# A change to a kernel

A Trainium2 kernel in raw Bass. Each change is traced through the code before it is run; then its result is given, and at the end why.

## The inputs

From the reference program:

~~~python
kernel_name = 'mk_seq_postln_d1_jaxref_r4_74fc23'
~~~

The reference program's inputs, by name, type and shape:

~~~text
L0_attn_x: float32 [8, 512, 512]
L0_attn_w_norm: float32 [512]
L0_attn_W_in: float32 [512, 2048]
L0_attn_conv_w: float32 [4, 1024]
L0_attn_conv_b: float32 [1024]
L0_attn_W_xp: float32 [1024, 160]
L0_attn_W_dt: float32 [128, 1024]
L0_attn_b_dt: float32 [1024]
L0_attn_A_log: float32 [1024, 16]
L0_attn_D: float32 [1024]
L0_attn_W_out: float32 [1024, 512]
L0_ffn_gate_w: float32 [8, 512]
L0_ffn_w1: float32 [8, 512, 352]
L0_ffn_w2: float32 [8, 352, 512]
L0_ffn_w3: float32 [8, 512, 352]
L0_ffn_sw1: float32 [512, 352]
L0_ffn_sw2: float32 [352, 512]
L0_ffn_sw3: float32 [512, 352]
~~~

## The kernel

This version passes the check below. Parts that the changes do not touch are left out, as marked.

~~~python
from contextlib import ExitStack
import concourse.bass as bass
from concourse import mybir
F32 = mybir.dt.float32
BF16 = mybir.dt.bfloat16
U32 = mybir.dt.uint32
ALU = mybir.AluOpType
ACT = mybir.ActivationFunctionType
P = 128
NB, L, DM = 8, 512, 512
DI, NS, RANK, TAPS = 1024, 16, 128, 4
KC = DM // P
BLK = DI // P
GB = BLK // 2
TT = L // P
EPS = 1e-5
GROUP_STEPS = NS
STEPS = 2 * GROUP_STEPS
SCANS = STEPS * GB
H_RING, DBU_RING, SOFTP_RING = 8, 4, 4
B_CHUNK = 1
B_LOADS = STEPS // B_CHUNK
FIRST_HALF = {
# ... lines 24 to 40 left out
SECOND_HALF = {
# ... lines 42 to 54 left out
    13: [("res", 3, 1), ("yt", 2, 1)],
    14: [("yt", 3, 1)],
}
JOBS_AT = {**FIRST_HALF, **{k + GROUP_STEPS: v for k, v in SECOND_HALF.items()}}
PER_SEQ = {"xt": TT, "u": BLK, "dt": 1, "bc": 1, "ct": 1, "delta": BLK, "res": BLK, "yt": BLK,
           "fin": BLK, "out": BLK}
_ORDER = [(kind, i) for k in sorted(JOBS_AT) for kind, i, _ in JOBS_AT[k] if kind not in ("dt", "bc")]
BANK_OF = {(kind.removesuffix("_begin"), i): n % 2 for n, (kind, i) in enumerate(_ORDER)}
SQUARE_AT, X_ROOT_AT, SCALE_AT = 2, 3, 4
SILU_U_AT = {15: 0, 19: 1}
SILU_RES_AT = {13: 0, 17: 1}
LOST_AT = {4: [(4, 0)], 6: [(5, 0)], 8: [(6, 0)], 10: [(7, 0)],
           23: [(0, 1)], 24: [(1, 1)], 25: [(2, 1)], 26: [(3, 1)]}
LN_AT = {6: [(4, 0), (5, 0)], 11: [(6, 0), (7, 0)], 26: [(0, 1), (1, 1)], 28: [(2, 1), (3, 1)]}
HOLD_AT = {7: [(4, 0), (5, 0)], 12: [(6, 0), (7, 0)], 27: [(0, 1), (1, 1)], 29: [(2, 1), (3, 1)]}
MADE_AT = {8: [(4, 0)], 9: [(5, 0)], 13: [(6, 0)], 14: [(7, 0)],
           28: [(0, 1)], 29: [(1, 1)], 30: [(2, 1)], 31: [(3, 1)]}
VARIANCE_AT, LN_ROOT_AT, SHIFT_AT, LAYERNORM_AT = 5, 6, 6, 8
NTOK = NB * L
NT = NTOK // P
E, TOPK, HID = 8, 2, 352
SCALE, NORM_EPS = 2.5, 1e-20
HC = [(lo, min(lo + P, HID)) for lo in range(0, HID, P)]
RING = 4
MOE_TILES = -(-(TOPK * NTOK // P + E - 1) // RING) * RING
LIST_ROWS = MOE_TILES * P
def jobs_at(step, first, last):
    return [(k, i, d) for k, i, d in JOBS_AT.get(step, []) if not (first and d < 0) and not (last and d > 0)]
def stages_at(table, step, last):
    return [(i, d) for i, d in table.get(step, []) if not (last and d > 0)]
def finished(jobs):
    return [job for job in jobs if not job[0].endswith("_begin")]
PROLOGUE = [(k, i, 1) for s in sorted(JOBS_AT) for k, i, d in JOBS_AT[s] if d > 0]
EPILOGUE = [(k, i, -1) for s in sorted(JOBS_AT) for k, i, d in JOBS_AT[s] if d < 0]
def snap(eng, v):
    return v if isinstance(v, int) else eng.snap(v)
def mamba(nc, t, counters):
    ctx = ExitStack()
    with ctx:
        def sb(name, shape, dt=F32):
            return ctx.enter_context(nc.sbuf_tensor(name, shape, dt))
        def sem(name):
            return counters.enter_context(nc.semaphore(name))
        w_in = sb("w_in", [P, KC, 2 * DI])
        w_xp = sb("w_xp", [P, BLK, RANK + 2 * NS])
        w_dt = sb("w_dt", [P, DI])
        w_out = sb("w_out", [P, BLK, DM])
# ... lines 102 to 107 left out
        ident = sb("ident", [P, P])
# ... lines 109 to 120 left out
        delta = sb("delta", [P, BLK, L])
# ... lines 122 to 134 left out
        ps = [ctx.enter_context(nc.psum_tensor(f"ps{i}", [P, 512], F32)) for i in range(8)]
        ht_ps, da_ps, job_ps = ps[0:4], ps[4:6], ps[6:8]
# ... lines 137 to 139 left out
        loaded = {n: sem(f"loaded_{n}") for n in big}
# ... lines 141 to 161 left out
        def sequences(eng, body):
            body(0, True, False)
            with eng.Fori(1, NB - 1) as b:
                body(b, False, False)
            body(NB - 1, False, True)
# ... lines 167 to 203 left out
            def body(b, first, last):
                for k in range(STEPS):
                    if k % B_CHUNK == 0:
                        c = k // B_CHUNK + 1
                        if c < B_LOADS:
                            load_b(b, c, first)
                        elif not last:
                            load_b(b + 1, 0, False)
                    if k == LAYERNORM_AT and not first:
                        store_x1(b - 1)
                    if k == 0 and not last:
                        load_x(b + 1)
                    if k == LAYERNORM_AT + 3:
                        load_re(b, first)
                    if k == 27 and not last:
                        store_b(b + 1)
# ... lines 220 to 223 left out
        def _(pool):
            pool.memset(ident[:], 0.0).then_inc(ident_zeroed, 1)
            pool.memset(minus_half[:], -0.5).then_inc(half_made, 1)
            pool.wait_ge(ident_zeroed, 1)
            pool.affine_select(out=ident[:], in_=ident[:], compare_op=ALU.not_equal, fill=1.0, base=0,
                               pattern=[[-1, P]], channel_multiplier=1).then_inc(ident_made, 1)
            pool.wait_ge(half_made, 1)
            def x_root(b):
                pool.wait_ge(x_meaned, TT * (b + 1))
                pool.tensor_tensor(x_rstd[:], x_sq[:], minus_half[:], ALU.pow).then_inc(x_rooted, 1)
            def make_lost(b, i):
                pool.wait_ge(back_made, BLK * b + i + 1)
                pool.tensor_tensor(softp[:, i % SOFTP_RING], softp[:, i % SOFTP_RING], du[:, i], ALU.subtract).then_inc(lost_made, 1)
                pool.wait_ge(lost_made, BLK * b + i + 1)
                pool.tensor_tensor(delta[:, i], delta[:, i], softp[:, i % SOFTP_RING], ALU.add).then_inc(lost_added, 1)
            def make_delta(b, i):
                pool.wait_ge(ln_held, BLK * b + i + 1)
                pool.tensor_tensor(delta[:, i], delta[:, i], softp[:, i % SOFTP_RING], ALU.add).then_inc(delta_made, 1)
            def make_du(b, i):
                pool.wait_ge(delta_made, BLK * b + i + 1)
                pool.wait_ge(u_made, 2 * b + i // GB + 1)
                pool.tensor_tensor(du[:, i], delta[:, i], u[:, i], ALU.mult).then_inc(du_made, 1)
            def ln_root(b):
                pool.wait_ge(ln_biased, b + 1)
                if not (isinstance(b, int) and b == 0):
                    pool.wait_ge(x1_made, TT * b)
                pool.tensor_tensor(ln_rstd[:], ln_var[:], minus_half[:], ALU.pow).then_inc(ln_rooted, 1)
            x_root(0)
            for i in range(GB):
                make_lost(0, i)
            for i in range(GB):
                make_delta(0, i)
                make_du(0, i)
            def body(b, first, last):
                for k in range(STEPS):
                    g, n = k // GROUP_STEPS, k % GROUP_STEPS
                    if k % B_CHUNK == 0:
                        c = k // B_CHUNK
                        pool.wait_ge(b_loaded[c % 2], 16 * (B_LOADS // 2 * b + c // 2 + 1))
                    if n == 0:
                        pool.wait_ge(du_made, BLK * b + GB * (g + 1))
                    for j in range(GB):
                        s = GB * k + j
                        if not (first and s < DBU_RING):
                            pool.wait_ge(scanned, SCANS * b + s - DBU_RING + 1)
                        pool.tensor_tensor(dbu[:, s % DBU_RING], du[:, g * GB + j],
                                           b_bc[:, (k // B_CHUNK) % 2, k % B_CHUNK], ALU.mult).then_inc(dbu_made, 1)
                    for i, d in stages_at(LOST_AT, k, last):
                        make_lost(b + d, i)
                    for i, d in stages_at(MADE_AT, k, last):
                        make_delta(b + d, i)
                        make_du(b + d, i)
                    if k == X_ROOT_AT and not last:
                        x_root(b + 1)
                    if k == LN_ROOT_AT and not first:
                        ln_root(b - 1)
            sequences(pool, body)
            ln_root(NB - 1)
        @block.scalar
        def _(act):
            act.wait_ge(small_loaded, 16 * len(small))
            act.activation(a_neg[:], a_neg[:], ACT.Exp).then_inc(a_exped, 1)
            def square(b, i):
# ... lines 287 to 294 left out
                act.wait_ge(x_squared, TT * b + i + 1)
                act.activation(x_sq[:, i:i + 1], x_sq[:, i:i + 1], ACT.Copy, scale=1.0 / DM, bias=EPS).then_inc(x_meaned, 1)
            def scale(b, i):
                act.wait_ge(x_rooted, b + 1)
                act.activation(x_in[:, i], x_in[:, i], ACT.Copy, scale=x_rstd[:, i:i + 1]).then_inc(x_scaled, 1)
            def silu_u(b, g):
                act.wait_ge(taken["u"], BLK * b + GB * (g + 1))
                act.activation(u[:, g * GB:(g + 1) * GB], u[:, g * GB:(g + 1) * GB], ACT.Silu).then_inc(u_made, 1)
            def silu_res(b, g):
                act.wait_ge(taken["res"], BLK * b + GB * (g + 1))
                act.activation(sres[:, g * GB:(g + 1) * GB], sres[:, g * GB:(g + 1) * GB], ACT.Silu).then_inc(res_made, 1)
            def consume(b0, jobs):
                for kind, i, d in finished(jobs):
                    b, bank, g = b0 + d, job_ps[BANK_OF[kind, i]], i // GB
                    started = isinstance(b, int) and b == 0
                    if kind in ("xt", "u", "dt", "bc", "delta", "res", "yt"):
                        act.wait_ge(filled[kind], PER_SEQ[kind] * b + i + 1)
                    if kind == "xt":
                        if not started:
                            act.wait_ge(filled["res"], BLK * b)
                            act.wait_ge(filled["u"], BLK * b)
                        act.activation(xn_t[:, :, i * P:(i + 1) * P], bank[:].rearrange("p (c t) -> p c t", c=KC), ACT.Copy).then_inc(taken["xt"], 1)
                    if kind == "u":
                        if not started:
                            act.wait_ge(du_made, BLK * (b - 1) + i + 1)
                            act.wait_ge(filled["yt"], BLK * (b - 1) + GB * (g + 1))
                            act.wait_ge(filled["bc"], b)
                        act.activation(u[:, i], bank[:], ACT.Identity, scale=conv_w[:, i, TAPS - 1:TAPS],
                                       bias=conv_b[:, i:i + 1]).then_inc(tap_made, 1)
                    if kind == "dt":
                        if not started:
                            act.wait_ge(filled["delta"], BLK * b)
                        act.activation(dt_r[:], bank[:], ACT.Copy).then_inc(taken["dt"], 1)
                    if kind == "bc":
                        if not started:
# ... lines 330 to 356 left out
            def take_ln(b, i):
                act.wait_ge(lost_added, BLK * b + i + 1)
                act.activation(softp[:, i % SOFTP_RING], du[:, i], ACT.Ln, bias=1.0).then_inc(ln_made, 1)
            def layernorm(b):
                act.wait_ge(shift_made, b + 1)
                for i in range(TT):
                    act.activation(acc[:, i], acc[:, i], ACT.Identity, scale=ln_rstd[:, i:i + 1],
                                   bias=ln_shift[:, i:i + 1]).then_inc(x1_made, 1)
            def decay(b, s, first):
                k, j = s // GB, s % GB
                g, n = k // GROUP_STEPS, k % GROUP_STEPS
                blk = g * GB + j
                if n == 0:
                    act.wait_ge(delta_made, BLK * b + blk + 1)
                if not (first and s < 2):
                    act.wait_ge(scanned, SCANS * b + s - 1)
                act.activation(da_ps[s % 2][:], delta[:, blk], ACT.Exp, scale=a_neg[:, blk, n:n + 1]).then_inc(da_made, 1)
            for i in range(TT):
                square(0, i)
            for i in range(TT):
                scale(0, i)
            for kind, i, d in PROLOGUE:
                consume(-1, [(kind, i, d)])
                if (kind, i) == ("u", BLK - 1):
                    silu_u(0, 0)
                    silu_u(0, 1)
                if (kind, i) == ("delta", GB - 1):
                    for ii in range(GB):
                        take_ln(0, ii)
            act.wait_ge(a_made, 1)
            decay(0, 0, True)
            decay(0, 1, True)
            def body(b, first, last):
                for k in range(STEPS):
                    for s in range(GB * k + 2, GB * k + GB + 2):
                        if s < SCANS:
                            decay(b, s, first)
                        elif not last:
                            decay(b + 1, s - SCANS, False)
                    if k == 0 and not first:
                        consume(b - 1, jobs_at(STEPS - 1, False, False))
                    if k > 0:
                        consume(b, jobs_at(k - 1, first, last))
                    for i, d in stages_at(LN_AT, k, last):
                        take_ln(b + d, i)
                    if not last:
                        if k == SQUARE_AT:
                            for i in range(TT):
                                square(b + 1, i)
                        if k == SCALE_AT:
                            for i in range(TT):
                                scale(b + 1, i)
                        if k in SILU_U_AT:
                            silu_u(b + 1, SILU_U_AT[k])
                    if k in SILU_RES_AT:
                        silu_res(b, SILU_RES_AT[k])
                    if k == LAYERNORM_AT and not first:
                        layernorm(b - 1)
            sequences(act, body)
            layernorm(NB - 1)
        @block.tensor
        def _(pe):
            for n in ("w_xp", "w_dt", "w_out"):
                pe.wait_ge(loaded[n], 16)
            pe.wait_ge(norm_folded, KC)
            pe.wait_ge(ident_made, 1)
            pe.wait_ge(diag_made, BLK)
            bank_user = [None, None]
            def fill(b0, part, i, d):
                kind = part.removesuffix("_begin")
                b, bank, g = b0 + d, job_ps[BANK_OF[kind, i]], i // GB
                user = bank_user[BANK_OF[kind, i]]
                if user is not None and part not in ("dt", "bc", "ct"):
                    k0, i0, d0 = user
                    pe.wait_ge(taken[k0], PER_SEQ[k0] * (b0 + d0) + i0 + 1)
                bank_user[BANK_OF[kind, i]] = (kind, i, d)
                if kind == "xt":
                    pe.wait_ge(x_scaled, TT * b + i + 1)
                    for c in range(KC):
                        last = pe.transpose(bank[:, c * P:(c + 1) * P], x_in[:, i, c * P:(c + 1) * P], ident[:])
                if kind in ("u", "res"):
                    if (kind, i) == ("u", 0):
                        pe.wait_ge(taken["xt"], TT * b + TT)
                    if (kind, i) == ("res", 0):
                        pe.wait_ge(taken["bc"], b + 1)
                    col = (DI if kind == "res" else 0) + i * P
                    for c in range(KC):
                        last = pe.matmul(bank[:], w_in[:, c, col:col + P], xn_t[:, c, :], start=c == 0, stop=c == KC - 1)
                if kind in ("dt", "bc"):
                    pe.wait_ge(u_made, 2 * b + (1 if part != kind else 2))
                    lo, hi = (0, RANK) if kind == "dt" else (RANK, RANK + 2 * NS)
                    for c in range(GB) if part != kind else range(GB, BLK):
# ... lines 449 to 473 left out
                    last.then_inc(filled[kind], 1)
            def rebase():
                for n in range(2):
                    k0, i0, d0 = bank_user[n]
                    bank_user[n] = (k0, i0, d0 - 1)
            for kind, i, d in PROLOGUE:
                fill(-1, kind, i, d)
            rebase()
            def body(b, first, last):
                for k in range(STEPS):
                    for j in range(GB):
                        s = GB * k + j
                        pe.wait_ge(scanned, SCANS * b + s + 1)
                        if j == 0 and not (first and k == 0):
                            pe.wait_ge(summed, TT * (STEPS * b + k))
                        for tt in range(TT):
                            turn = pe.transpose(ht_ps[tt][:, j * P:(j + 1) * P], h[:, s % H_RING, tt * P:(tt + 1) * P], ident[:])
                        turn.then_inc(turned, 1)
                    for kind, i, d in jobs_at(k, first, last):
                        fill(b, kind, i, d)
                rebase()
            sequences(pe, body)
            for kind, i, d in EPILOGUE:
                fill(NB, kind, i, d)
        @block.vector
        def _(dve):
            dve.wait_ge(small_loaded, 16 * len(small))
            dve.wait_ge(loaded["w_in"], 16)
            for c in range(KC):
                dve.tensor_scalar(w_in[:, c], w_in[:, c], w_norm[:, c:c + 1], None, ALU.mult).then_inc(norm_folded, 1)
            dve.wait_ge(a_exped, 1)
            dve.tensor_scalar(a_neg[:], a_neg[:], -1.0, None, ALU.mult).then_inc(a_made, 1)
            dve.wait_ge(ident_made, 1)
            for i in range(BLK):
                dve.tensor_scalar(diag_d[:, i], ident[:], skip[:, i:i + 1], None, ALU.mult).then_inc(diag_made, 1)
            def consume(b0, jobs):
                for kind, i, d in finished(jobs):
                    b, bank, g = b0 + d, job_ps[BANK_OF[kind, i]], i // GB
                    if kind == "u":
                        dve.wait_ge(tap_made, BLK * b + i + 1)
                        for tap in range(1, TAPS):
                            if tap > 1:
                                dve.wait_ge(conv_step, (TAPS - 2) * (BLK * b + i) + tap - 1)
                            add = dve.scalar_tensor_tensor(u[:, i, tap:L], bank[:, 0:L - tap], conv_w[:, i, TAPS - 1 - tap:TAPS - tap],
                                                           u[:, i, tap:L], ALU.mult, ALU.add)
                            if tap < TAPS - 1:
                                add.then_inc(conv_step, 1)
                        add.then_inc(taken["u"], 1)
                    if kind == "ct":
                        dve.wait_ge(filled["ct"], b + 1)
                        if not (isinstance(b, int) and b == 0):
                            dve.wait_ge(c_copied, b)
                        dve.tensor_copy(c_next[:], bank[:, 0:TT * 2 * NS].rearrange("p (t n) -> p t n", t=TT)[:, :, NS:2 * NS]).then_inc(taken["ct"], 1)
                    if kind == "fin":
                        dve.wait_ge(filled["fin"], BLK * b + i + 1)
                        dve.wait_ge(res_made, 2 * b + (2 if g else 1))
                        dve.tensor_tensor(sres[:, i], bank[:], sres[:, i], ALU.mult).then_inc(taken["fin"], 1)
                    if kind == "out":
                        tt = i % GB
                        dve.wait_ge(filled["out"], BLK * b + i + 1)
                        if g == 0:
                            if tt == 0:
                                dve.wait_ge(re_loaded, 16 * (b + 1))
                            dve.scalar_tensor_tensor(acc[:, tt], acc[:, tt], 2.0, bank[:], ALU.mult, ALU.add).then_inc(taken["out"], 1)
                        else:
                            dve.wait_ge(taken["out"], BLK * b + tt + 1)
                            dve.tensor_tensor(acc[:, tt], bank[:], acc[:, tt], ALU.add).then_inc(taken["out"], 1)
                            dve.wait_ge(taken["out"], BLK * b + i + 1)
                            dve.bn_stats(stats[:, tt], acc[:, tt]).then_inc(stats_made, 1)
            def hold_ln(b, i):
                dve.wait_ge(ln_made, BLK * b + i + 1)
                dve.scalar_tensor_tensor(softp[:, i % SOFTP_RING], softp[:, i % SOFTP_RING], 0.0, du[:, i],
                                         ALU.max, ALU.min).then_inc(ln_held, 1)
# ... lines 547 to 557 left out
            def shifts(b):
                dve.wait_ge(ln_rooted, b + 1)
                dve.scalar_tensor_tensor(ln_shift[:], ln_both[:, :, 0], -0.5, ln_rstd[:], ALU.mult, ALU.mult).then_inc(shift_made, 1)
            def sum_states(b, k, first):
# ... lines 562 to 568 left out
                if n == 0:
                    dve.wait_ge(taken["yt"], BLK * b + GB * (g + 1))
                dve.wait_ge(turned, SCANS * b + GB * (k + 1))
                for tt in range(TT):
                    if n > 0:
                        dve.wait_ge(summed, TT * (STEPS * b + k - 1) + tt + 1)
                    dve.scalar_tensor_tensor(y_t[:, g, tt], ht_ps[tt][:], c_now[:, tt, n:n + 1], y_t[:, g, tt],
                                             ALU.mult, ALU.add).then_inc(summed, 1)
            for kind, i, d in PROLOGUE:
                consume(-1, [(kind, i, d)])
                if (kind, i) == ("delta", GB - 1):
                    for ii in range(GB):
                        hold_ln(0, ii)
            def body(b, first, last):
                for k in range(STEPS):
                    for j in range(GB):
                        s = GB * k + j
                        dve.wait_ge(da_made, SCANS * b + s + 1)
                        dve.wait_ge(dbu_made, SCANS * b + s + 1)
                        if not (first and s < H_RING):
                            dve.wait_ge(turned, SCANS * b + s - H_RING + 1)
                        dve.tensor_tensor_scan(h[:, s % H_RING], da_ps[s % 2][:], dbu[:, s % DBU_RING], 0.0,
                                               ALU.mult, ALU.add).then_inc(scanned, 1)
                    if k > 0:
                        sum_states(b, k - 1, first)
                        consume(b, jobs_at(k - 1, first, last))
                    elif not first:
                        sum_states(b - 1, STEPS - 1, False)
                        consume(b - 1, jobs_at(STEPS - 1, False, False))
                    for i, d in stages_at(HOLD_AT, k, last):
                        hold_ln(b + d, i)
                    if k == VARIANCE_AT and not first:
                        variances(b - 1)
                    if k == SHIFT_AT and not first:
                        shifts(b - 1)
            sequences(dve, body)
            sum_states(NB - 1, STEPS - 1, False)
            consume(NB, EPILOGUE)
            variances(NB - 1)
            shifts(NB - 1)
def moe(nc, t, counters):
    ctx = ExitStack()
    with ctx:
        def sb(name, shape, dt=F32):
            return ctx.enter_context(nc.sbuf_tensor(name, shape, dt))
        def sem(name):
            return counters.enter_context(nc.semaphore(name))
        def sems(name, n=RING):
            return [sem(f"{name}{i}") for i in range(n)]
        w13 = sb("w13", [P, E + 1, KC, 2 * HID])
        w2 = sb("w2", [P, E + 1, len(HC), DM])
        gate = sb("gate", [P, KC, E])
        ident = sb("identity", [P, P])
        before = sb("before", [P, P], BF16)
        ones = sb("ones", [P, P], BF16)
        minus_half = sb("minus_halves", [P, 1])
        xg = sb("xg", [P, RING, DM])
        xt = sb("xt", [P, KC, P])
        act_h = sb("act_h", [P, HID])
        gated = sb("gated", [P, HID])
        gt = sb("gt", [P, len(HC), P])
        y = sb("y", [P, 2, DM])
        yg = sb("yg", [P, 2, TOPK, DM])
        scores = sb("scores", [P, NT, E])
# ... lines 633 to 642 left out
        dest = sb("dest", [P, TOPK, NT], U32)
        total = sb("total", [P, NT])
        share = sb("share", [P, TOPK, NT])
        token = sb("token", [P, NT], U32)
# ... lines 647 to 653 left out
        slot = sb("slot", [P, MOE_TILES])
        past = sb("past", [P, E, MOE_TILES])
        owner = sb("owner", [P, MOE_TILES])
        starts = sb("starts", [P, E])
        expert = sb("expert", [P, MOE_TILES], U32)
        zero = sb("zero", [P, LIST_ROWS // P], U32)
        put_at = sb("put_at", [P, RING, TOPK], U32)
        put = sb("put", [P, RING], U32)
        got = sb("got", [P, RING], U32)
        take_at = sb("take_at", [P, 2, TOPK], U32)
        stats = sb("row_stats", [P, 2, 6])
        pair = sb("pair", [P, 2, 2])
        gap = sb("gap", [P, 2])
        var = sb("var", [P, 2])
        rstd = sb("rstd", [P, 2])
        shift = sb("shift", [P, 2])
        ps = [ctx.enter_context(nc.psum_tensor(f"moe_ps{i}", [P, 512], F32)) for i in range(7)]
        x_ps, h_ps, u_ps, g_ps, y_ps, route_ps, count_ps = ps
        w_loaded = sem("experts_loaded")
        gate_loaded = sem("gate_loaded")
        rx_loaded, r_turned, r_copied, r_gated, scored = sems("rx_loaded"), sem("r_turned"), sem("r_copied"), sem("r_gated"), sem("scored")
        made = sem("constants_made")
        zeroed, topped, found, routed = sem("zeroed"), sem("topped"), sem("found"), sem("routed")
        both_made, counted, dest_made, rows_made = sem("both_made"), sem("counted"), sem("dest_made"), sem("rows_made")
        table_cleared, put_copied, put_done = sem("table_cleared"), sem("put_copied"), sems("put_done")
        got_loaded, gathered, x_loaded = sems("got_loaded"), sems("gathered"), sems("x_in")
        x_turned, x_copied, upped, h_made, g_made, g_turned, g_copied, downed = (
            sem(n) for n in ("x_turned", "x_copied", "upped", "h_made", "g_made", "g_turned", "g_copied", "downed"))
        y_made, y_stored = sem("y_made"), sems("y_stored", 2)
        take_copied, taken = sem("take_copied"), sems("rows_taken", 2)
        added, row_stated, row_step, row_vared, rooted, shifted, out_made, out_stored = (
            sem("added"), sem("row_stated"), sem("row_step"), sem("row_vared"), sem("rooted"), sem("shifted"), sem("out_made"), sems("out_stored", 2))
        put_ready, gather_ready, take_ready = sem("put_ready"), sem("gather_ready"), sem("take_ready")
        block = ctx.enter_context(nc.Block())
        def rings(eng, n, body):
            turns = n // RING
            body(0, True, False)
            with eng.Fori(1, turns - 1) as r:
                body(r, False, False)
            body(turns - 1, False, True)
        @block.sync
        def _(sp):
            sp.dma_start(gate[:], t["gate"]).then_inc(gate_loaded, 16)
            def load_route(r, first, last):
                for i in range(RING):
                    at = snap(sp, (r * RING + i) * P)
                    if not first:
                        sp.wait_ge(r_turned, RING * (r - 1) + i + 1)
                    sp.dma_start(xg[:, i], t["x1"][bass.ds(at, P), :]).then_inc(rx_loaded[i], 16)
            rings(sp, NT, load_route)
            for e in range(E + 1):
                sp.dma_start(w13[:, e], t["w13"][e]).then_inc(w_loaded, 16)
                sp.dma_start(w2[:, e], t["w2"][e]).then_inc(w_loaded, 16)
            for i in range(RING):
                sp.wait_ge(put_done[i], 16 * TOPK * (NT // RING))
            def load_got(r, first, last):
                for i in range(RING):
                    at = snap(sp, (r * RING + i) * P)
                    if not first:
                        sp.wait_ge(gathered[i], 16 * r)
                    sp.dma_start(got[:, i:i + 1], t["lists"][bass.ds(at, P), :]).then_inc(got_loaded[i], 16)
            rings(sp, MOE_TILES, load_got)
            def load_shared(r, first, last):
                for i in range(RING):
                    at = snap(sp, (r * RING + i) * P)
                    if first:
                        sp.wait_ge(x_turned, MOE_TILES - RING + i + 1)
                    else:
                        sp.wait_ge(added, TOPK * 2 * (RING * (r - 1) + i + 1))
                    sp.dma_start(xg[:, i], t["x1"][bass.ds(at, P), :]).then_inc(x_loaded[i], 16)
            rings(sp, NT, load_shared)
        @block.gpsimd
        def _(pool):
# ... lines 727 to 747 left out
            then(pool.iota(slot_i[:], pattern=[[1, MOE_TILES]], base=0, channel_multiplier=0))
            then(pool.iota(token[:], pattern=[[P, NT]], base=0, channel_multiplier=1))
            assert steps == CONSTANTS
            pool.wait_ge(dest_made, 1)
            pool.wait_ge(table_cleared, 16)
            def put_tokens(r, first, last):
                for i in range(RING):
                    if not first:
                        pool.wait_ge(put_done[i], 16 * TOPK * r)
                    pool.tensor_copy(put[:, i:i + 1], token[:, bass.ds(r * RING + i, 1)]).then_inc(put_copied, 1)
                    pool.tensor_copy(put_at[:, i, :], dest[:, :, bass.ds(r * RING + i, 1)]).then_inc(put_copied, 1)
                pool.wait_ge(put_copied, 2 * (RING * r + RING))
                pool.sem_inc(put_ready, 1)
                for i in range(RING):
                    for c in range(TOPK):
                        pool.indirect_dma_start(t["lists"], bass.IndirectOffsetOnAxis(ap=put_at[:, i, c:c + 1], axis=0),
                                                put[:, i:i + 1], None).then_inc(put_done[i], 16)
            rings(pool, NT, put_tokens)
            def gather(r, first, last):
                for i in range(RING):
                    if first:
                        pool.wait_ge(r_turned, NT)
                    else:
                        pool.wait_ge(x_turned, RING * (r - 1) + i + 1)
                    pool.wait_ge(got_loaded[i], 16 * (r + 1))
                    pool.sem_inc(gather_ready, 1)
                    pool.indirect_dma_start(xg[:, i], None, t["x1"],
                                            bass.IndirectOffsetOnAxis(ap=got[:, i:i + 1], axis=0)).then_inc(gathered[i], 16)
            rings(pool, MOE_TILES, gather)
            for n in range(2):
                pool.wait_ge(y_stored[n], 16 * (MOE_TILES // 2))
            def take(r, first, last):
                for i in range(RING):
                    q = RING * r + i
                    if not (first and i < 2):
                        pool.wait_ge(added, TOPK * 2 * (q - 1))
                    pool.tensor_copy(take_at[:, i % 2, :], dest[:, :, bass.ds(q, 1)]).then_inc(take_copied, 1)
                    pool.wait_ge(take_copied, q + 1)
                    pool.sem_inc(take_ready, 1)
                    for c in range(TOPK):
                        pool.indirect_dma_start(yg[:, i % 2, c], None, t["y_rows"],
                                                bass.IndirectOffsetOnAxis(ap=take_at[:, i % 2, c:c + 1], axis=0)).then_inc(taken[i % 2], 16)
                    if not (first and i == 0):
                        root(q - 1, (i - 1) % 2)
# ... lines 792 to 794 left out
            rings(pool, NT, take)
            root(NT - 1, 1)
        @block.tensor
        def _(pe):
            pe.wait_ge(made, CONSTANTS)
            pe.wait_ge(gate_loaded, 16)
            def route(r, first, last):
                for i in range(RING):
                    q = RING * r + i
                    pe.wait_ge(rx_loaded[i], 16 * (r + 1))
                    if not (first and i == 0):
                        pe.wait_ge(r_copied, q)
                    for c in range(KC):
                        turn = pe.transpose(x_ps[:, c * P:(c + 1) * P], xg[:, i, c * P:(c + 1) * P], ident[:])
                    turn.then_inc(r_turned, 1)
                    pe.wait_ge(r_copied, q + 1)
                    if not (first and i == 0):
                        pe.wait_ge(scored, q)
                    for c in range(KC):
                        last_mm = pe.matmul(route_ps[:, 0:E], xt[:, c], gate[:, c], start=c == 0, stop=c == KC - 1)
                    last_mm.then_inc(r_gated, 1)
            rings(pe, NT, route)
            pe.wait_ge(both_made, 1)
            pe.matmul(route_ps[:, 0:E * NT], before[:], both[:].rearrange("p e i -> p (e i)"), start=True, stop=True)
            pe.matmul(count_ps[:, 0:E * NT], ones[:], both[:].rearrange("p e i -> p (e i)"), start=True, stop=True).then_inc(counted, 1)
            def turn_x(q0, r, i):
                pe.wait_ge((x_loaded if q0 else gathered)[i], 16 * (r + 1))
                if not (isinstance(r, int) and q0 + RING * r + i == 0):
                    pe.wait_ge(x_copied, q0 + RING * r + i)
                for c in range(KC):
                    turn = pe.transpose(x_ps[:, c * P:(c + 1) * P], xg[:, i, c * P:(c + 1) * P], ident[:])
                turn.then_inc(x_turned, 1)
            def up(q, e, at_zero):
                pe.wait_ge(x_copied, q + 1)
                if not at_zero:
                    pe.wait_ge(g_made, q)
                for out, lo in ((h_ps, 0), (u_ps, HID)):
                    for c in range(KC):
                        last_mm = pe.matmul(out[:, 0:HID], xt[:, c], w13[:, e, c, lo:lo + HID], start=c == 0, stop=c == KC - 1)
                last_mm.then_inc(upped, 1)
            def turn_g(q, at_zero):
                pe.wait_ge(g_made, q + 1)
                for n, (lo, hi) in enumerate(HC):
                    turn = pe.transpose(g_ps[0:hi - lo, n * P:(n + 1) * P], gated[:, lo:hi], ident[:])
                turn.then_inc(g_turned, 1)
            def down(q, e, at_zero):
                pe.wait_ge(g_copied, q + 1)
                if not at_zero:
                    pe.wait_ge(y_made, q)
                for n, (lo, hi) in enumerate(HC):
                    last_mm = pe.matmul(y_ps[:], gt[0:hi - lo, n], w2[0:hi - lo, e, n], start=n == 0, stop=n == len(HC) - 1)
                last_mm.then_inc(downed, 1)
            pe.wait_ge(w_loaded, 2 * 16 * (E + 1))
            pe.wait_ge(rows_made, 1)
            turn_x(0, 0, 0)
# ... lines 850 to 875 left out
                        down(q - 1, E, False)
                    turn_g(q, False)
            rings(pe, NT, shared)
            down(MOE_TILES + NT - 1, E, False)
        @block.scalar
        def _(act):
            def route(r, first, last):
                for i in range(RING):
                    q = RING * r + i
                    act.wait_ge(r_turned, q + 1)
                    if not (first and i == 0):
                        act.wait_ge(r_gated, q)
                    act.activation(xt[:].rearrange("p c t -> p (c t)"), x_ps[:], ACT.Copy).then_inc(r_copied, 1)
                    act.wait_ge(r_gated, q + 1)
                    act.activation(scores[:, bass.ds(q, 1), :], route_ps[:, 0:E], ACT.Sigmoid).then_inc(scored, 1)
            rings(act, NT, route)
            def copy_x(q, at_zero):
                act.wait_ge(x_turned, q + 1)
                if at_zero:
                    act.wait_ge(r_gated, NT)
                else:
                    act.wait_ge(upped, q)
                act.activation(xt[:].rearrange("p c t -> p (c t)"), x_ps[:], ACT.Copy).then_inc(x_copied, 1)
            def silu_h(q, at_zero):
                act.wait_ge(upped, q + 1)
                if not at_zero:
                    act.wait_ge(g_made, q)
                act.activation(act_h[:], h_ps[:, 0:HID], ACT.Silu).then_inc(h_made, 1)
            def give_y(q, n, at, started):
                act.wait_ge(downed, q + 1)
                if started is not None:
                    act.wait_ge(y_stored[n], started)
                act.activation(y[:, n], y_ps[:], ACT.Copy).then_inc(y_made, 1)
                act.wait_ge(y_made, q + 1)
                act.dma_start(t["y_rows"][bass.ds(at, P), :], y[:, n]).then_inc(y_stored[n], 16)
            copy_x(0, True)
            def experts(r, first, last):
# ... lines 913 to 1052 left out
CONSTANTS = 14
def kernel(**inputs):
# ... lines 1055 to 1079 left out
    t = {n: nc.dram_tensor(n + "_dram", a.shape, mybir.dt.from_np(a.dtype), kind="ExternalInput").ap()
         for n, a in arrays.items()}
    t["b_rows"] = nc.dram_tensor("b_rows_dram", (NB * NS, L), F32, kind="Internal").ap()
    t["x1"] = nc.dram_tensor("x1_dram", (NTOK, DM), F32, kind="Internal").ap()
    t["y_rows"] = nc.dram_tensor("y_rows_dram", (LIST_ROWS, DM), F32, kind="Internal").ap()
    t["lists"] = nc.dram_tensor("lists_dram", (LIST_ROWS, 1), U32, kind="Internal").ap()
    t["out"] = nc.dram_tensor("out_dram", (NTOK, DM), F32, kind="ExternalOutput").ap()
# ... lines 1087 to 1092 left out
~~~

## The check

Each version is built for the chip and then run in the instruction-level simulator with its race detector on. The run must end, and the outputs must be finite and agree with the reference within bounds. A version can fail by a data race, a semaphore race, a deadlock, NaN or inf, wrong values, a read of memory that it has not written, or a refusal by the build. The simulator fills memory that was never written with NaN and refuses most reads of bytes that still belong to an earlier tile.

## Change 1, to the kernel above

~~~diff
--- before.py
+++ after.py
@@ -58,8 +58,6 @@
 JOBS_AT = {**FIRST_HALF, **{k + GROUP_STEPS: v for k, v in SECOND_HALF.items()}}
 PER_SEQ = {"xt": TT, "u": BLK, "dt": 1, "bc": 1, "ct": 1, "delta": BLK, "res": BLK, "yt": BLK,
            "fin": BLK, "out": BLK}
-_ORDER = [(kind, i) for k in sorted(JOBS_AT) for kind, i, _ in JOBS_AT[k] if kind not in ("dt", "bc")]
-BANK_OF = {(kind.removesuffix("_begin"), i): n % 2 for n, (kind, i) in enumerate(_ORDER)}
 SQUARE_AT, X_ROOT_AT, SCALE_AT = 2, 3, 4
 SILU_U_AT = {15: 0, 19: 1}
 SILU_RES_AT = {13: 0, 17: 1}
@@ -86,6 +84,11 @@
     return [job for job in jobs if not job[0].endswith("_begin")]
 PROLOGUE = [(k, i, 1) for s in sorted(JOBS_AT) for k, i, d in JOBS_AT[s] if d > 0]
 EPILOGUE = [(k, i, -1) for s in sorted(JOBS_AT) for k, i, d in JOBS_AT[s] if d < 0]
+def banks_of(jobs):
+    begun = [(kind.removesuffix("_begin"), i) for kind, i, _ in jobs if kind not in ("dt", "bc")]
+    return {job: n % 2 for n, job in enumerate(begun)}
+STEP_BANKS = banks_of([job for s in sorted(JOBS_AT) for job in JOBS_AT[s]])
+PROLOGUE_BANKS, EPILOGUE_BANKS = banks_of(PROLOGUE), banks_of(EPILOGUE)
 def snap(eng, v):
     return v if isinstance(v, int) else eng.snap(v)
 def mamba(nc, t, counters):
@@ -251,7 +254,10 @@
             x_root(0)
             for i in range(GB):
                 make_lost(0, i)
-            for i in range(GB):
+                if i >= 2:
+                    make_delta(0, i - 2)
+                    make_du(0, i - 2)
+            for i in range(2, GB):
                 make_delta(0, i)
                 make_du(0, i)
             def body(b, first, last):
@@ -303,9 +309,9 @@
             def silu_res(b, g):
                 act.wait_ge(taken["res"], BLK * b + GB * (g + 1))
                 act.activation(sres[:, g * GB:(g + 1) * GB], sres[:, g * GB:(g + 1) * GB], ACT.Silu).then_inc(res_made, 1)
-            def consume(b0, jobs):
+            def consume(b0, jobs, banks=STEP_BANKS):
                 for kind, i, d in finished(jobs):
-                    b, bank, g = b0 + d, job_ps[BANK_OF[kind, i]], i // GB
+                    b, bank, g = b0 + d, job_ps[banks[kind, i]], i // GB
                     started = isinstance(b, int) and b == 0
                     if kind in ("xt", "u", "dt", "bc", "delta", "res", "yt"):
                         act.wait_ge(filled[kind], PER_SEQ[kind] * b + i + 1)
@@ -376,13 +382,17 @@
             for i in range(TT):
                 scale(0, i)
             for kind, i, d in PROLOGUE:
-                consume(-1, [(kind, i, d)])
+                consume(-1, [(kind, i, d)], PROLOGUE_BANKS)
+                if (kind, i) == ("u", GB):
+                    silu_u(0, 0)
                 if (kind, i) == ("u", BLK - 1):
-                    silu_u(0, 0)
                     silu_u(0, 1)
-                if (kind, i) == ("delta", GB - 1):
-                    for ii in range(GB):
-                        take_ln(0, ii)
+                if (kind, i) == ("delta", 2):
+                    take_ln(0, 0)
+                    take_ln(0, 1)
+                if (kind, i) == ("delta", 3):
+                    take_ln(0, 2)
+                    take_ln(0, 3)
             act.wait_ge(a_made, 1)
             decay(0, 0, True)
             decay(0, 1, True)
@@ -416,20 +426,19 @@
             layernorm(NB - 1)
         @block.tensor
         def _(pe):
-            for n in ("w_xp", "w_dt", "w_out"):
-                pe.wait_ge(loaded[n], 16)
+            first_use = {("dt_begin", 0): "w_xp", ("delta", 0): "w_dt", ("yt", 0): "w_out"}
             pe.wait_ge(norm_folded, KC)
             pe.wait_ge(ident_made, 1)
             pe.wait_ge(diag_made, BLK)
             bank_user = [None, None]
-            def fill(b0, part, i, d):
+            def fill(b0, part, i, d, banks=STEP_BANKS):
                 kind = part.removesuffix("_begin")
-                b, bank, g = b0 + d, job_ps[BANK_OF[kind, i]], i // GB
-                user = bank_user[BANK_OF[kind, i]]
+                b, bank, g = b0 + d, job_ps[banks[kind, i]], i // GB
+                user = bank_user[banks[kind, i]]
                 if user is not None and part not in ("dt", "bc", "ct"):
                     k0, i0, d0 = user
                     pe.wait_ge(taken[k0], PER_SEQ[k0] * (b0 + d0) + i0 + 1)
-                bank_user[BANK_OF[kind, i]] = (kind, i, d)
+                bank_user[banks[kind, i]] = (kind, i, d)
                 if kind == "xt":
                     pe.wait_ge(x_scaled, TT * b + i + 1)
                     for c in range(KC):
@@ -477,7 +486,9 @@
                     k0, i0, d0 = bank_user[n]
                     bank_user[n] = (k0, i0, d0 - 1)
             for kind, i, d in PROLOGUE:
-                fill(-1, kind, i, d)
+                if (kind, i) in first_use:
+                    pe.wait_ge(loaded[first_use[kind, i]], 16)
+                fill(-1, kind, i, d, PROLOGUE_BANKS)
             rebase()
             def body(b, first, last):
                 for k in range(STEPS):
@@ -494,7 +505,7 @@
                 rebase()
             sequences(pe, body)
             for kind, i, d in EPILOGUE:
-                fill(NB, kind, i, d)
+                fill(NB, kind, i, d, EPILOGUE_BANKS)
         @block.vector
         def _(dve):
             dve.wait_ge(small_loaded, 16 * len(small))
@@ -506,9 +517,9 @@
             dve.wait_ge(ident_made, 1)
             for i in range(BLK):
                 dve.tensor_scalar(diag_d[:, i], ident[:], skip[:, i:i + 1], None, ALU.mult).then_inc(diag_made, 1)
-            def consume(b0, jobs):
+            def consume(b0, jobs, banks=STEP_BANKS):
                 for kind, i, d in finished(jobs):
-                    b, bank, g = b0 + d, job_ps[BANK_OF[kind, i]], i // GB
+                    b, bank, g = b0 + d, job_ps[banks[kind, i]], i // GB
                     if kind == "u":
                         dve.wait_ge(tap_made, BLK * b + i + 1)
                         for tap in range(1, TAPS):
@@ -575,7 +586,7 @@
                     dve.scalar_tensor_tensor(y_t[:, g, tt], ht_ps[tt][:], c_now[:, tt, n:n + 1], y_t[:, g, tt],
                                              ALU.mult, ALU.add).then_inc(summed, 1)
             for kind, i, d in PROLOGUE:
-                consume(-1, [(kind, i, d)])
+                consume(-1, [(kind, i, d)], PROLOGUE_BANKS)
                 if (kind, i) == ("delta", GB - 1):
                     for ii in range(GB):
                         hold_ln(0, ii)
@@ -603,7 +614,7 @@
                         shifts(b - 1)
             sequences(dve, body)
             sum_states(NB - 1, STEPS - 1, False)
-            consume(NB, EPILOGUE)
+            consume(NB, EPILOGUE, EPILOGUE_BANKS)
             variances(NB - 1)
             shifts(NB - 1)
 def moe(nc, t, counters):
@@ -623,7 +634,7 @@
         ones = sb("ones", [P, P], BF16)
         minus_half = sb("minus_halves", [P, 1])
         xg = sb("xg", [P, RING, DM])
-        xt = sb("xt", [P, KC, P])
+        xt = sb("xt", [P, 2, KC, P])
         act_h = sb("act_h", [P, HID])
         gated = sb("gated", [P, HID])
         gt = sb("gt", [P, len(HC), P])
@@ -657,8 +668,8 @@
         starts = sb("starts", [P, E])
         expert = sb("expert", [P, MOE_TILES], U32)
         zero = sb("zero", [P, LIST_ROWS // P], U32)
-        put_at = sb("put_at", [P, RING, TOPK], U32)
-        put = sb("put", [P, RING], U32)
+        put_at = sb("put_at", [P, 2 * RING, TOPK], U32)
+        put = sb("put", [P, 2 * RING], U32)
         got = sb("got", [P, RING], U32)
         take_at = sb("take_at", [P, 2, TOPK], U32)
         stats = sb("row_stats", [P, 2, 6])
@@ -669,13 +680,14 @@
         shift = sb("shift", [P, 2])
         ps = [ctx.enter_context(nc.psum_tensor(f"moe_ps{i}", [P, 512], F32)) for i in range(7)]
         x_ps, h_ps, u_ps, g_ps, y_ps, route_ps, count_ps = ps
+        r_x_ps, r_score_ps = (x_ps, h_ps), (u_ps, g_ps)
         w_loaded = sem("experts_loaded")
         gate_loaded = sem("gate_loaded")
         rx_loaded, r_turned, r_copied, r_gated, scored = sems("rx_loaded"), sem("r_turned"), sem("r_copied"), sem("r_gated"), sem("scored")
         made = sem("constants_made")
         zeroed, topped, found, routed = sem("zeroed"), sem("topped"), sem("found"), sem("routed")
         both_made, counted, dest_made, rows_made = sem("both_made"), sem("counted"), sem("dest_made"), sem("rows_made")
-        table_cleared, put_copied, put_done = sem("table_cleared"), sem("put_copied"), sems("put_done")
+        table_cleared, put_copied, put_done = sem("table_cleared"), sem("put_copied"), sems("put_done", 2)
         got_loaded, gathered, x_loaded = sems("got_loaded"), sems("gathered"), sems("x_in")
         x_turned, x_copied, upped, h_made, g_made, g_turned, g_copied, downed = (
             sem(n) for n in ("x_turned", "x_copied", "upped", "h_made", "g_made", "g_turned", "g_copied", "downed"))
@@ -701,11 +713,8 @@
                         sp.wait_ge(r_turned, RING * (r - 1) + i + 1)
                     sp.dma_start(xg[:, i], t["x1"][bass.ds(at, P), :]).then_inc(rx_loaded[i], 16)
             rings(sp, NT, load_route)
-            for e in range(E + 1):
-                sp.dma_start(w13[:, e], t["w13"][e]).then_inc(w_loaded, 16)
-                sp.dma_start(w2[:, e], t["w2"][e]).then_inc(w_loaded, 16)
-            for i in range(RING):
-                sp.wait_ge(put_done[i], 16 * TOPK * (NT // RING))
+            for half in range(2):
+                sp.wait_ge(put_done[half], 16 * TOPK * NT // 2)
             def load_got(r, first, last):
                 for i in range(RING):
                     at = snap(sp, (r * RING + i) * P)
@@ -751,18 +760,20 @@
             pool.wait_ge(dest_made, 1)
             pool.wait_ge(table_cleared, 16)
             def put_tokens(r, first, last):
-                for i in range(RING):
+                for half in range(2):
+                    slots = range(half * RING, (half + 1) * RING)
                     if not first:
-                        pool.wait_ge(put_done[i], 16 * TOPK * r)
-                    pool.tensor_copy(put[:, i:i + 1], token[:, bass.ds(r * RING + i, 1)]).then_inc(put_copied, 1)
-                    pool.tensor_copy(put_at[:, i, :], dest[:, :, bass.ds(r * RING + i, 1)]).then_inc(put_copied, 1)
-                pool.wait_ge(put_copied, 2 * (RING * r + RING))
-                pool.sem_inc(put_ready, 1)
-                for i in range(RING):
-                    for c in range(TOPK):
-                        pool.indirect_dma_start(t["lists"], bass.IndirectOffsetOnAxis(ap=put_at[:, i, c:c + 1], axis=0),
-                                                put[:, i:i + 1], None).then_inc(put_done[i], 16)
-            rings(pool, NT, put_tokens)
+                        pool.wait_ge(put_done[half], 16 * TOPK * RING * r)
+                    for i in slots:
+                        pool.tensor_copy(put[:, i:i + 1], token[:, bass.ds(r * 2 * RING + i, 1)]).then_inc(put_copied, 1)
+                        pool.tensor_copy(put_at[:, i, :], dest[:, :, bass.ds(r * 2 * RING + i, 1)]).then_inc(put_copied, 1)
+                    pool.wait_ge(put_copied, 2 * RING * (2 * r + half + 1))
+                    pool.sem_inc(put_ready, 1)
+                    for i in slots:
+                        for c in range(TOPK):
+                            pool.indirect_dma_start(t["lists"], bass.IndirectOffsetOnAxis(ap=put_at[:, i, c:c + 1], axis=0),
+                                                    put[:, i:i + 1], None).then_inc(put_done[half], 16)
+            rings(pool, NT // 2, put_tokens)
             def gather(r, first, last):
                 for i in range(RING):
                     if first:
@@ -798,22 +809,26 @@
         def _(pe):
             pe.wait_ge(made, CONSTANTS)
             pe.wait_ge(gate_loaded, 16)
+            def weigh(q, n, early):
+                pe.wait_ge(r_copied, q + 1)
+                if not early:
+                    pe.wait_ge(scored, q - 1)
+                for c in range(KC):
+                    last_mm = pe.matmul(r_score_ps[n][:, 0:E], xt[:, n, c], gate[:, c], start=c == 0, stop=c == KC - 1)
+                last_mm.then_inc(r_gated, 1)
             def route(r, first, last):
                 for i in range(RING):
                     q = RING * r + i
                     pe.wait_ge(rx_loaded[i], 16 * (r + 1))
+                    if not (first and i < 2):
+                        pe.wait_ge(r_copied, q - 1)
+                    for c in range(KC):
+                        turn = pe.transpose(r_x_ps[i % 2][:, c * P:(c + 1) * P], xg[:, i, c * P:(c + 1) * P], ident[:])
+                    turn.then_inc(r_turned, 1)
                     if not (first and i == 0):
-                        pe.wait_ge(r_copied, q)
-                    for c in range(KC):
-                        turn = pe.transpose(x_ps[:, c * P:(c + 1) * P], xg[:, i, c * P:(c + 1) * P], ident[:])
-                    turn.then_inc(r_turned, 1)
-                    pe.wait_ge(r_copied, q + 1)
-                    if not (first and i == 0):
-                        pe.wait_ge(scored, q)
-                    for c in range(KC):
-                        last_mm = pe.matmul(route_ps[:, 0:E], xt[:, c], gate[:, c], start=c == 0, stop=c == KC - 1)
-                    last_mm.then_inc(r_gated, 1)
+                        weigh(q - 1, (i - 1) % 2, first and i < 3)
             rings(pe, NT, route)
+            weigh(NT - 1, 1, False)
             pe.wait_ge(both_made, 1)
             pe.matmul(route_ps[:, 0:E * NT], before[:], both[:].rearrange("p e i -> p (e i)"), start=True, stop=True)
             pe.matmul(count_ps[:, 0:E * NT], ones[:], both[:].rearrange("p e i -> p (e i)"), start=True, stop=True).then_inc(counted, 1)
@@ -830,7 +845,7 @@
                     pe.wait_ge(g_made, q)
                 for out, lo in ((h_ps, 0), (u_ps, HID)):
                     for c in range(KC):
-                        last_mm = pe.matmul(out[:, 0:HID], xt[:, c], w13[:, e, c, lo:lo + HID], start=c == 0, stop=c == KC - 1)
+                        last_mm = pe.matmul(out[:, 0:HID], xt[:, 0, c], w13[:, e, c, lo:lo + HID], start=c == 0, stop=c == KC - 1)
                 last_mm.then_inc(upped, 1)
             def turn_g(q, at_zero):
                 pe.wait_ge(g_made, q + 1)
@@ -879,23 +894,30 @@
             down(MOE_TILES + NT - 1, E, False)
         @block.scalar
         def _(act):
+            for e in range(E + 1):
+                act.dma_start(w13[:, e], t["w13"][e]).then_inc(w_loaded, 16)
+                act.dma_start(w2[:, e], t["w2"][e]).then_inc(w_loaded, 16)
+            def score(q, n):
+                act.wait_ge(r_gated, q + 1)
+                act.activation(scores[:, bass.ds(q, 1), :], r_score_ps[n][:, 0:E], ACT.Sigmoid).then_inc(scored, 1)
             def route(r, first, last):
                 for i in range(RING):
                     q = RING * r + i
                     act.wait_ge(r_turned, q + 1)
+                    if not (first and i < 2):
+                        act.wait_ge(r_gated, q - 1)
+                    act.activation(xt[:, i % 2].rearrange("p c t -> p (c t)"), r_x_ps[i % 2][:], ACT.Copy).then_inc(r_copied, 1)
                     if not (first and i == 0):
-                        act.wait_ge(r_gated, q)
-                    act.activation(xt[:].rearrange("p c t -> p (c t)"), x_ps[:], ACT.Copy).then_inc(r_copied, 1)
-                    act.wait_ge(r_gated, q + 1)
-                    act.activation(scores[:, bass.ds(q, 1), :], route_ps[:, 0:E], ACT.Sigmoid).then_inc(scored, 1)
+                        score(q - 1, (i - 1) % 2)
             rings(act, NT, route)
+            score(NT - 1, 1)
             def copy_x(q, at_zero):
                 act.wait_ge(x_turned, q + 1)
                 if at_zero:
                     act.wait_ge(r_gated, NT)
                 else:
                     act.wait_ge(upped, q)
-                act.activation(xt[:].rearrange("p c t -> p (c t)"), x_ps[:], ACT.Copy).then_inc(x_copied, 1)
+                act.activation(xt[:, 0].rearrange("p c t -> p (c t)"), x_ps[:], ACT.Copy).then_inc(x_copied, 1)
             def silu_h(q, at_zero):
                 act.wait_ge(upped, q + 1)
                 if not at_zero:
~~~

### Trace

1. The hunks in order:
- `BANK_OF` gives way to `STEP_BANKS`, `PROLOGUE_BANKS` and `EPILOGUE_BANKS`, all over `job_ps` = `ps[6:8]`.
- The Pool prologue interleaves `make_lost` with `make_delta`/`make_du` (`softp`, `delta`, `du`).
- ACT and DVE `consume` and PE `fill` take a bank map.
- The ACT prologue moves `silu_u(0, 0)` and the `take_ln` calls.
- PE weight waits move to `first_use`.
- MoE: `xt` doubles; `put`/`put_at` have 8 slots; `put_done` has 2 semaphores.
- Expert weight loads move from SP to the start of ACT.
- Routing is pipelined over `r_x_ps` (`x_ps`, `h_ps`) and `r_score_ps` (`u_ps`, `g_ps`).

2. Bank maps. `STEP_BANKS` is computed from the same order as the old map, so body banks do not change. In the prologue PE, ACT and DVE are all handed the same map, in the epilogue PE and DVE. `fill` records `bank_user[banks[kind, i]]` and waits on `taken[k0]` of that user. `rebase()` carries the prologue's final users into the first body with `d0 - 1`. A first body fill into either bank therefore waits on the prologue's real last user, whichever bank that is. After the last body, `fill(NB, ...)` does the same. The loop body starts from the users left by an identical step table.

3. Can a bank opened by a `_begin` part be hit before its finish? A second counted job between the two parts would land in the same bank and wait for a `taken` that needs the finish. The full alternating order works, so it has at most one counted job between them. Filtering on `d > 0` only removes jobs, so the prologue has no more.

4. `ct` skips the bank wait. Its previous same-bank user is two counted places back. Filtering moves that user to the same place or earlier; if it stays the same, whatever wait orders it in the full table is not weakened. The `ct` branch of `fill` is left out.

5. Pool prologue: lost 0, lost 1, lost 2, delta/du 0, lost 3, delta/du 1, delta/du 2, delta/du 3. Each counter still rises in index order. Could this form a cycle with ACT?
- ACT after delta 2 runs `take_ln(0, 0)` and `take_ln(0, 1)`, needing `lost_added` 1 and 2. Pool reaches these without any `ln_held`.
- Pool's lost 2 follows ACT's work on delta 2. Then `make_delta(0, 0)` waits `ln_held` 1. DVE gives that after passing ("delta", 3), where its shown `consume` has no delta branch; it needs only `ln_made` 1.
- ACT proceeds to delta 3, then `take_ln(0, 2)` (`lost_added` 3, met) and `take_ln(0, 3)` (`lost_added` 4). Lost 3 follows du 0, which needs `u_made` 1, already given.

No cycle is visible; the ACT delta branch and the `back_made` increment are left out. Slots `softp[0..3]` are distinct, and `du[:, 0]` is overwritten only after `delta_made` 1, hence after `hold_ln` has read it.

6. `silu_u(0, 0)` after u 4 waits `taken["u"] >= 4`, the last taps of blocks 0 to 3. DVE is then on blocks 4 and later. `u_made` still counts g = 0, then g = 1. A `dt_begin` that needed `u_made` 1 worked when it came after u 7, so the earlier increment cannot block it.

7. Weight waits. The removed ones are `w_xp`, `w_dt` and `w_out`. The new keys fire at `("dt_begin", 0)`, `("delta", 0)` and `("yt", 0)`. Does each fire before its first reader? The printed `("yt", 2, 1)` and `("yt", 3, 1)` are in PROLOGUE, and `filled["yt"]` counts from block 0, so yt 0 belongs there too, ahead of any `out` job in a body. Take_ln keyed on delta 2 and 3 puts delta 0 there as well. Whether `dt_begin` precedes `bc_begin` lies in omitted table lines; `fill` needs a begin part for these kinds, and `dt` is always named first. This stays a small uncertainty. `w_in` remains covered by `norm_folded`.

8. Weight loads on ACT. ACT can issue DMAs, and no wait precedes them. Mamba's SBUF tensors end with its context, and its Block ends before this Block begins. SP already loaded `gate` and x1 tiles at the start of this Block. The total is 18 DMAs × 16 = 288, and PE waits `2 * 16 * (E + 1)` = 288, so no partial count is used.

9. Put ring. `rings(pool, 16, ...)` gives r = 0, 1..2, 3. Indices `r * 8 + i` run 0..31. At r = 0, `put_copied` waits are 8 and 16; at r = 2, 40 and 48; at r = 3, 56 and 64. Each half adds 4 × 2 × 16 = 128 per turn, and `put_done[half]` waits `128 * r`, so every earlier DMA of that half is finished and no later one has been issued. The Trainium skill's DMA page warns about two in-flight DMAs sharing a semaphore; here only the full sum is awaited, so a later DMA cannot fill the count. SP waits 16·2·32//2 = 512 = 4 × 128. `put_ready` rises 8 times, as before.

10. PE routing.
- q = 0: transpose into `x_ps`.
- q = 1: transpose into `h_ps`, then `weigh(0, 0, True)`, waiting `r_copied` 1.
- q = 2: `r_copied` 1 frees `x_ps`, then `weigh(1, 1, True)`.
- q = 3: `r_copied` 2, then `weigh(2, 0, False)`, waiting `scored` 1, so `u_ps` has been read.
- q = 4: (i − 1) % 2 = 1 suits tile 3; `scored` 2 covers tile 1.
- Tail: `weigh(31, 1, False)` waits `r_copied` 32 and `scored` 30.

11. ACT routing. The copy of q into `xt[:, q % 2]` waits `r_gated >= q - 1`, which covers tile q − 2. Then `score(q - 1)` waits `r_gated` q. Is there a cycle? `weigh(q - 1)` needs copy q − 1 and score q − 3, both earlier in ACT order than score q − 1. Transpose q needs copy q − 2. SP's xg reload needs only older `r_turned` values. None arises. PE writes and ACT reads are on different banks or separated by these waits.

12. Handover to experts. `turn_x(0, 0, 0)` reuses `x_ps` after `r_copied` 32. `up` writes `h_ps` and `u_ps`; tile 31's copy is covered. What of score 30 in `u_ps`? `up` waits `x_copied` 1 from an ACT copy issued after scores 30 and 31, and the Trainium skill's PSUM page makes the ScalarE queue strict FIFO. `rows_made`, which derives from the scores, also precedes it, though its producer is omitted. `copy_x` waits `r_gated` 32 before overwriting `xt[:, 0]`, and `up` reads `xt[:, 0, c]`, the copy's destination.

13. Space: `xt` grows by 2048 B, `put_at` by 32 B and `put` by 16 B per partition. The printed large tensors come to about 188 KB and the rest is partly omitted, so the total cannot be formed; growth is small.

14. Weighing: no printed line yields a fault. The riskiest access is the ring-of-two score bank, closed by `pe.wait_ge(scored, q - 1)`. Residual doubt rests on the hidden order of prologue jobs for `w_xp` and on the hidden delta branch. The forecast is that the version passes.

Verdict before the run: it passes the check (chance of passing: 87 in 100).

### Result

The version passed the check.

## Why change 1 passed

A near version deadlocked:

~~~text
DeadlockException: Deadlock detected!
simulate(): machine quiescent with 56 timeline(s) still parked — deadlock:
  core 0 I-2090: parked on SemWait { wait: SyncWait { sync_type: semaphore, id: 152, ant_name: Some("lost_added"), wait_mode: sem_ge_imm, wait_value: Some(4), wait_reg: None }, receive_overhead_ns: 8 }
  core 0 I-3962: parked on SemWait { wait: SyncWait { sync_type: semaphore, id: 118, ant_name: Some("taken_bc"), wait_mode: sem_ge_imm, wait_value: Some(1), wait_reg: None }, receive_overhead_ns: 29 }
[cut]
~~~

From that version to this one:

~~~diff
--- before.py
+++ after.py
@@ -588,6 +588,7 @@
             for kind, i, d in PROLOGUE:
                 consume(-1, [(kind, i, d)], PROLOGUE_BANKS)
-            for i in range(GB):
-                hold_ln(0, i)
+                if (kind, i) == ("delta", GB - 1):
+                    for ii in range(GB):
+                        hold_ln(0, ii)
             def body(b, first, last):
                 for k in range(STEPS):
~~~

The change makes Pool interleave: `make_delta(0, i - 2)` for block 0 now comes before `make_lost(0, 3)`, and it waits `ln_held` 1. DVE must therefore reach `hold_ln(0, 0)` without needing ACT to get past `take_ln(0, 3)`, which waits for that `make_lost(0, 3)`. The line that secures this is DVE's `if (kind, i) == ("delta", GB - 1):` inside the PROLOGUE loop. There `hold_ln(0, 0)` needs only `ln_made` 1, which ACT's `take_ln(0, 0)` has given.

The near version held only after the whole PROLOGUE. Its message shows I-2090 parked on `lost_added` 4, which is ACT's `take_ln(0, 3)`. I-3962 is parked on `taken_bc` 1, likely PE's `fill` of `("res", 0)`. The cycle is then:
- ACT waits for Pool's lost 3.
- Pool stands behind `make_delta(0, 0)`, waiting `ln_held` 1.
- DVE is likely still at a later prologue job, before its holds.
- PE, which would fill that job, waits for `taken["bc"]`, whose increment likely lies further on in ACT's stream.

The message names neither Pool's nor DVE's wait. With Pool's old order, all four lost steps came before any `ln_held` wait, so this cycle had no link there. The rule comes from the code: each engine runs its stream in order. The message confirms the stop.

The trace in hindsight. The forecast was right. Step 5 decided it: it gave Pool's order correctly, placed the hold after `("delta", 3)` and followed `ln_held` 1 back to `ln_made` 1. Recounted and sound: 128 per half and 512 at SP (step 9), `scored` 1 at tile 2 and 30 at the tail (step 10), 288 (step 8), 2048 B for `xt` (step 13). Step 14 named the score bank as the riskiest place; the near run shows the hold placement is one that really breaks. Steps 3, 4, 5, 7 and 8 leaned partly on left-out lines: the job tables, the `ct` fill, the `back_made` increment, "`dt` is always named first" and the order of the two Blocks. The pass settles these doubts for the simulator only; a chip run is not run.

To carry over. When one engine's prologue is interleaved so that a later step now stands behind another engine's signal, check that the signalling engine issues it before any job that needs the engines waiting on that later step to get past that wait.
